# A change to a kernel

A Trainium2 kernel in raw Bass. Each change is traced through the code before it is run; then its result is given, and at the end why.

## The inputs

From the reference program:

~~~python
kernel_name = 'mk_seq_postln_d1_jaxref_r4_f3a9bd'
_drawn_inputs = setup_inputs
def setup_inputs(seed: int=0):
    np.random.seed(seed)
    _w = jnp.asarray
    def _L0_attn_setup():
        import jax, jax.numpy as jnp
        import numpy as np
        B, L, D = (2, 512, 256)
        H = 16
        DH = D // H
        def rope_tables(seq_len, dim):
            inv_freq = 1.0 / 10000.0 ** (jnp.arange(0, dim, 2, dtype=jnp.float32) / dim)
            t = jnp.arange(seq_len, dtype=jnp.float32)
            freqs = jnp.outer(t, inv_freq)
            emb = jnp.concatenate([freqs, freqs], -1)
            return (jnp.cos(emb), jnp.sin(emb))
        def rotate_half(x):
            x1, x2 = (x[..., :x.shape[-1] // 2], x[..., x.shape[-1] // 2:])
            return jnp.concatenate([-x2, x1], axis=-1)
        key = jax.random.key(seed)
        k1, k2, k3 = jax.random.split(key, 3)
        x = jax.random.normal(k1, (B, L, D), dtype=jnp.float32)
        Wqkv = jax.random.normal(k2, (D, 3 * D), dtype=jnp.float32) / np.sqrt(D)
        Wo = jax.random.normal(k3, (D, D), dtype=jnp.float32) / np.sqrt(D)
        return {'x': x, 'Wqkv': Wqkv, 'Wo': Wo}
    _L0_attn_in = _L0_attn_setup()
    def _L0_ffn_setup():
        import jax, jax.numpy as jnp
        import numpy as np
        D, H, O, E, TOPK = (256, 1024, 256, 8, 2)
        B, S = (4, 256)
        key = jax.random.key(seed)
        ks = jax.random.split(key, 12)
        std = 0.02
        return {'hidden_states': jax.random.normal(ks[0], (B, S, D), dtype=jnp.float32), 'norm_weight': jnp.ones((D,), dtype=jnp.float32), 'router_w': jax.random.normal(ks[1], (E, D), dtype=jnp.float32) * std, 'sw1': jax.random.normal(ks[2], (D, H), dtype=jnp.float32) * (1.0 / np.sqrt(D)), 'sb1': jnp.zeros((H,), dtype=jnp.float32), 'sw2': jax.random.normal(ks[3], (H, O), dtype=jnp.float32) * (1.0 / np.sqrt(H)), 'sb2': jnp.zeros((O,), dtype=jnp.float32), 'ew1': jax.random.normal(ks[4], (E, D, H), dtype=jnp.float32) * (1.0 / np.sqrt(D)), 'eb1': jnp.zeros((E, H), dtype=jnp.float32), 'ew2': jax.random.normal(ks[5], (E, H, O), dtype=jnp.float32) * (1.0 / np.sqrt(H)), 'eb2': jnp.zeros((E, O), dtype=jnp.float32)}
    _L0_ffn_in = _L0_ffn_setup()
    _d = {'L0_attn_x': _L0_attn_in['x'], 'L0_attn_Wqkv': _L0_attn_in['Wqkv'], 'L0_attn_Wo': _L0_attn_in['Wo'], 'L0_ffn_norm_weight': _L0_ffn_in['norm_weight'], 'L0_ffn_router_w': _L0_ffn_in['router_w'], 'L0_ffn_sw1': _L0_ffn_in['sw1'], 'L0_ffn_sb1': _L0_ffn_in['sb1'], 'L0_ffn_sw2': _L0_ffn_in['sw2'], 'L0_ffn_sb2': _L0_ffn_in['sb2'], 'L0_ffn_ew1': _L0_ffn_in['ew1'], 'L0_ffn_eb1': _L0_ffn_in['eb1'], 'L0_ffn_ew2': _L0_ffn_in['ew2'], 'L0_ffn_eb2': _L0_ffn_in['eb2']}
    _x0 = _d['L0_attn_x']
    _d['L0_attn_x'] = jax.random.normal(jax.random.fold_in(jax.random.key(seed), 1), (8, 512, 256), dtype=_x0.dtype)
    del _x0
    return _d
def setup_inputs(seed=0):
    import zlib
    import numpy as np
    out = dict(_drawn_inputs(seed))
    spreads = {'L0_ffn_norm_weight': (1.0, 0.2),
     'L0_ffn_sb1': (0.0, 0.1),
     'L0_ffn_sb2': (0.0, 0.1),
     'L0_ffn_eb1': (0.0, 0.1),
     'L0_ffn_eb2': (0.0, 0.1)}
    factors = {}
    for name, (base, spread) in spreads.items():
        noise = np.random.default_rng([zlib.crc32(name.encode()), seed]).standard_normal(out[name].shape)
        drawn = base * np.exp(spread * noise) if base else spread * noise
        out[name] = jnp.asarray(drawn.astype(out[name].dtype))
    for name, factor in factors.items():
        out[name] = (out[name] * factor).astype(out[name].dtype)
    return out
~~~

## The kernel

This version passes the check below. Parts that the changes do not touch are left out, as marked.

~~~python
from contextlib import ExitStack
import concourse.bass as bass
from concourse import mybir
import numpy as np
F32 = mybir.dt.float32
F32R = mybir.dt.float32r
BF16 = mybir.dt.bfloat16
U32 = mybir.dt.uint32
I32 = mybir.dt.int32
ALU = mybir.AluOpType
ACT = mybir.ActivationFunctionType
AX_X = mybir.AxisListType.X
P = 128
class Steps:
    def __init__(self, nc, ctx, tag):
        self.nc, self.ctx, self.tag = nc, ctx, tag
    def sb(self, name, shape, dt):
        return self.ctx.enter_context(self.nc.sbuf_tensor(f"{self.tag}_{name}", shape, dt))
    def ps(self, name, shape, dt):
# ... lines 20 to 26 stand in the diff
    B = T // L
    NT = L // P
    DC = D // P
    G = 4
    HG = H // G
    U = G * NT
# ... lines 33 to 41 left out
    QK_LEAD, V_LEAD = 6, 4
# ... lines 43 to 52 left out
    with ExitStack() as ctx:
        a = Steps(nc, ctx, "att")
        w = a.sb("w", [P, DC, 3 * D], F32)
        cos = a.sb("cos", [P, NT, DH], F32)
        sin = a.sb("sin", [P, NT, DH], F32)
        xt = a.sb("xt", [P, 2, DC, L], F32)
        wh = a.sb("wh", [P, DC, 3 * D], F32R)
        wl = a.sb("wl", [P, DC, 3 * D], F32R)
        xh = a.sb("xh", [P, 2, DC, L], F32R)
        xl = a.sb("xl", [P, 2, DC, L], F32R)
# ... lines 63 to 86 left out
        s_w = a.sem("w_loaded")
# ... lines 88 to 143 left out
        block = ctx.enter_context(nc.Block())
        @block.sync
        def _(sp):
            x_seq = xT.rearrange("(c p) (b l) -> b p c l", p=P, l=L)
            out_seq = attn_out.rearrange("(b t p) d -> b p t d", t=NT, p=P)
            sp.dma_start(w[:, :, :], Wqkv.rearrange("(c p) n -> p c n", p=P)).then_inc(s_w, 16)
            sp.dma_start(xt[:, 0, :, :], x_seq[0]).then_inc(s_x[0], 16)
            sp.dma_start(cos[:, :, :], rope_cos).then_inc(s_tab, 16)
            sp.dma_start(sin[:, :, :], rope_sin).then_inc(s_tab, 16)
            sp.dma_start(xt[:, 1, :, :], x_seq[1]).then_inc(s_x[1], 16)
            sp.wait_ge(s_init, 5)
            slots = slots_x.rearrange("(p r) d -> p (r d)", p=P)
            zeroed = 0
            for c in range(0, slots.shape[1], zero.shape[1]):
# ... lines 158 to 163 stand in the diff
                    sp.dma_start(xt[:, k, :, :], x_seq[bass.ds(2 + k + i * 2, 1)].rearrange("o p c l -> p (o c) l")).then_inc(s_x[k], 16)
                    sp.wait_ge(s_onrm, HG * (k + 1) + i * (2 * HG))
                    sp.dma_start(out_seq[bass.ds(k + i * 2, 1)].rearrange("o p t d -> p (o t) d"), ob[:, k, :, :]).then_inc(s_ost[k], 16)
            for k in range(2):
                sp.wait_ge(s_onrm, HG * (B - 1 + k))
# ... lines 169 to 173 left out
        def _(pool):
# ... lines 175 to 210 left out
        def _(pe):
# ... lines 212 to 242 left out
            def take_psX(p, use, it):
                if it is not None:
                    last = {QK: (s_mev, 2 * p + 2, 2), OUT: (s_qrd, p + QK_LEAD + 1, 1), VALUE: (s_onrm, p, 1),
                            MAX0: (s_vev, p + V_LEAD + 1, 1), MAX1: (s_mev, 2 * p + 3, 2)}[use]
                    wait(pe, it, *last)
# ... lines 248 to 276 left out
            def project(tile, c, it, value):
# ... lines 278 to 283 left out
                rows = slice(t * P, (t + 1) * P)
                pe.matmul(o, xh[:, b % 2, c, rows], wh[:, c, cols], start=(c == 0), stop=False)
                pe.matmul(o, xh[:, b % 2, c, rows], wl[:, c, cols], start=False, stop=False)
                m = pe.matmul(o, xl[:, b % 2, c, rows], wh[:, c, cols], start=False, stop=(c == DC - 1))
                if c == DC - 1:
                    m.then_inc(s_vmm if value else s_qmm, 1)
            def period(p, it):
                for u in range(U):
# ... lines 292 to 307 left out
                    if u == PROJECT_V and valid(p + V_LEAD, NT * B):
                        for c in range(DC):
# ... lines 310 to 312 left out
        def _(act):
# ... lines 314 to 318 left out
            def copy_head(h, it):
                g = h // G
                wait(act, it, s_tmm, h + 1, G)
                act.activation(qk[0:KR, g % RING, h % G, :, :], psT[0:KR, :, :], ACT.Copy).then_inc(s_tev, 1)
            def copy_out(g, it):
                wait(act, it, s_pv, NT * (g + 1), NT)
                act.activation(oT[:, :], psV[:, :], ACT.Copy).then_inc(s_oev, 1)
            def copy_v(tile, it):
# ... lines 327 to 330 left out
                act.activation(V[:, b % 2, t, :, 0:DH], psX[:, 0:D].rearrange("p (h d) -> p h d", d=DH), ACT.Copy).then_inc(s_vev, 1)
            def spread(tile, it):
# ... lines 333 to 335 left out
                act.activation(q[:, :, 1:3, :], q[:, :, 0:1, :].to_broadcast([P, H, 2, DH]), ACT.Copy)
                act.activation(k[:, :, 3:6:2, :], k[:, :, 0:1, :].to_broadcast([P, H, 2, DH]), ACT.Copy)
                act.activation(q[:, :, 3, :], q[:, :, 4, :], ACT.Copy)
                act.activation(k[:, :, 1, :], k[:, :, 4, :], ACT.Copy).then_inc(s_stk, 1)
            def x_hi(b, it):
# ... lines 341 to 343 left out
                act.activation(xh[:, b % 2], xt[:, b % 2], ACT.Copy).then_inc(s_xh, 1)
            act.wait_ge(s_w, 16)
            act.activation(wh[:, :, :], w[:, :, :], ACT.Copy).then_inc(s_wh, 1)
# ... lines 347 to 349 left out
            act.activation(qk[96:99, :, :, 1, :], zero[96:99, 0:L].unsqueeze(1).unsqueeze(1).to_broadcast([3, RING, G, L]),
                           ACT.Copy, bias=1.0).then_inc(s_const, 1)
# ... lines 352 to 369 left out
        def _(dve):
            LINKS = 4
            done = [0]
            def link(ins):
                ins.then_inc(s_dve, 1)
                done[0] += 1
# ... lines 376 to 400 left out
            def norm_out(g, k, it):
# ... lines 402 to 406 left out
                else:
# ... lines 408 to 414 left out
                    dve.tensor_tensor(ob[:, b % 2, :, hg * G * DH:(hg + 1) * G * DH].rearrange("p t (j d) -> p t j d", d=DH),
                                      o[:, :, 0:DH].rearrange("p (t j) d -> p t j d", j=G),
                                      rden[:, :].rearrange("p (t j) -> p t j", j=G).unsqueeze(3).to_broadcast([P, NT, G, DH]),
                                      ALU.mult).then_inc(s_onrm, 1)
            def rope(tile, k, it):
                b, t = tile // NT, tile % NT
                x, half = heads_of(psX), DH // 2
                def table(tb, c0, c1):
                    return tb[:, t, c0:c1].unsqueeze(1).to_broadcast([P, 2 * H, c1 - c0])
# ... lines 424 to 463 left out
                    if u in NORM_OUT and valid(p - 1, NG):
                        norm_out(p - 1, NORM_OUT.index(u), it)
                    if u == SPLIT_MAX and valid(p + 1, NG):
                        for k in range(4):
                            split_max(p + 1, k, it)
            def after_loop():
# ... lines 470 to 488 stand in the diff
        xr = a.sb("xr", [P, 2, NT, D], F32)
        aT = a.sb("aT", [P, 2, D], F32)
        y = a.sb("y", [P, 4, D], F32)
        st = a.sb("st", [P, 4, 6], F32)
        mv = a.sb("mv", [P, 4, 2], F32)
        sd = a.sb("sd", [P, 4, 4], F32)
        ms = a.sb("ms", [P, 4, 1], F32)
        sw = [a.sb(f"sw{i}", [P, SWP, 512], F32) for i in range(2)]
        psT = [a.ps(f"psT{i}", [P, 512], F32) for i in range(2)]
# ... lines 498 to 506 stand in the diff
        s_tcp = a.sem("attn_copied")
        s_prj = a.sem("projected")
        s_y = a.sem("residual_added")
        s_var = a.sem("variance")
        s_sd = a.sem("deviation")
# ... lines 512 to 516 left out
        s_row = a.sem("normed")
        s_ntr = a.sem("normed_turned")
        s_ncp = a.sem("normed_copied")
        s_log = a.sem("logits")
        s_lcp = a.sem("logits_copied")
        s_dve = a.sem("vector_chain")
# ... lines 523 to 538 stand in the diff
                        sp.dma_start(w[:, :, :].rearrange("p a b -> p (a b)").rearrange("p (c n) -> p c n", n=n),
                                     src.rearrange("(c p) n -> p c n", p=P)).then_inc(s_sw, 16)
                    sp.dma_start(m.sb1[:, :], sb1c).then_inc(s_sw, 16)
                    sp.dma_start(m.sb2[:, :], sb2.partition_broadcast(P)).then_inc(s_sw, 16)
        @block.gpsimd
        def _(pool):
# ... lines 545 to 553 left out
            pool.wait_ge(s_w, 48)
            pool.wait_ge(s_sw, 64)
            for i in range(TILES):
                pool.wait_ge(s_x1, i + 1)
                pool.tensor_tensor(rows[:, i, :], m.acc[:, i, :], nw[:, :], ALU.mult).then_inc(s_xw, 1)
# ... lines 559 to 569 left out
        def _(pe):
            pe.wait_ge(s_id, 2)
            pe.wait_ge(s_w, 48)
            for slot in range(SLOTS):
                turn, proj, norm, route = stages(slot, (0, 1, 6, 7))
                if turn is not None:
# ... lines 576 to 582 stand in the diff
                        ins = pe.transpose(psT[i % 2][:, c * P:(c + 1) * P], at[:, b % 2, t, c * P:(c + 1) * P], ident[:, :])
                    ins.then_inc(s_ttr, 1)
                if proj is not None:
                    i = proj
                    pe.wait_ge(s_tcp, i + 1)
                    if i >= 2:
                        pe.wait_ge(s_y, i - 1)
                    for c in range(DC):
                        ins = pe.matmul(psP[i % 2][:, 0:D], aT[:, i % 2, c * P:(c + 1) * P], wo[:, c, :],
                                        start=(c == 0), stop=(c == DC - 1))
                    ins.then_inc(s_prj, 1)
                if norm is not None:
                    i = norm
# ... lines 596 to 598 left out
                    for c in range(DC):
                        ins = pe.transpose(psN[i % 2][:, c * P:(c + 1) * P], rows[:, i, c * P:(c + 1) * P], ident[:, :])
                    ins.then_inc(s_ntr, 1)
                if route is not None:
# ... lines 603 to 606 left out
                    for c in range(DC):
                        ins = pe.matmul(psL[i % 2][:, 0:E], m.rowsT[:, c, i * P:(i + 1) * P], rw[:, c, :],
                                        start=(c == 0), stop=(c == DC - 1))
                    ins.then_inc(s_log, 1)
        @block.scalar
        def _(act):
            act.wait_ge(s_id, 4)
            for slot in range(SLOTS):
                turn, dev, rms, scale, norm, route = stages(slot, (0, 2, 3, 5, 6, 7))
                if turn is not None:
# ... lines 617 to 620 left out
                    act.activation(aT[:, i % 2, :], psT[i % 2][:, 0:D], ACT.Copy).then_inc(s_tcp, 1)
                if SPLIT_FROM <= slot < SPLIT_FROM + 4 * SWP and (slot - SPLIT_FROM) % 2 == 0:
                    q = (slot - SPLIT_FROM) // 2
                    act.wait_ge(s_sw, 64)
                    act.activation(m.sw_hi[q // SWP][:, q % SWP, :], sw[q // SWP][:, q % SWP, :], ACT.Copy).then_inc(s_swh, 1)
# ... lines 626 to 633 left out
                if scale is not None:
# ... lines 635 to 637 left out
                    act.activation(rows[:, i, :], rows[:, i, :], ACT.Identity, scale=sd[:, i % 4, 3:4]).then_inc(s_row, 1)
                if norm is not None:
                    i = norm
                    act.wait_ge(s_ntr, i + 1)
                    act.activation(m.rowsT[:, :, i * P:(i + 1) * P], psN[i % 2][:, 0:D].rearrange("p (c q) -> p c q", c=DC),
                                   ACT.Copy).then_inc(s_ncp, 1)
                if route is not None:
                    i = route
                    act.wait_ge(s_log, i + 1)
                    act.activation(m.logits[:, i, :], psL[i % 2][:, 0:E], ACT.Copy).then_inc(s_lcp, 1)
        @block.vector
        def _(dve):
            done = [0]
            def link(ins):
                ins.then_inc(s_dve, 1)
                done[0] += 1
                dve.wait_ge(s_dve, done[0])
            dve.wait_ge(s_w, 48)
            for slot in range(SLOTS):
# ... lines 657 to 664 left out
                                             ALU.mult, ALU.mult).then_inc(s_ms, 1)
                if rms is not None:
                    i = rms
                    dve.wait_ge(s_rms, i + 1)
                    dve.reciprocal(sd[:, i % 4, 3:4], sd[:, i % 4, 2:3]).then_inc(s_irms, 1)
                if proj is not None:
# ... lines 671 to 677 stand in the diff
                    link(dve.bn_stats(st[:, i % 4, :], y[:, i % 4, :]))
                    dve.bn_aggr(mv[:, i % 4, :], st[:, i % 4, :]).then_inc(s_var, 1)
class Nth:
    def __init__(self, k, it=None, base=0):
        self.k, self.it, self.base = k, it, base
        self.parity = k % 2
        self.n = k if it is None else k + it * 2
# ... lines 685 to 698 left out
class Shared:
    def __init__(self, a, m, first, buffers=1):
        self.m, self.first, self.buffers = m, first, buffers
        self.DC, self.D = m.rowsT.shape[1], m.acc.shape[2]
        self.HC = m.sb1.shape[1]
        self.BL = 2 * P
        self.xh = a.sb("xh", [P, 2, self.DC, self.BL], F32R)
        self.xl = a.sb("xl", [P, 2, self.DC, self.BL], F32R)
        self.h32 = a.sb("h32", [P, 4, self.BL], F32)
        self.hh = [a.sb(f"hh{i}", [P, self.HC, self.BL], F32R) for i in range(buffers)]
        self.hl = [a.sb(f"hl{i}", [P, self.HC, self.BL], F32R) for i in range(buffers)]
        self.psU = [a.ps(f"psU{i}", [P, 512], F32) for i in range(4)]
        self.psD = [a.ps(f"psD{i}", [P, 2, self.D], F32) for i in range(2)]
        self.rows_hi_ready, self.rows_lo_ready = a.sem("rows_hi"), a.sem("rows_lo")
        self.up_done = a.sem("up")
        self.hi_ready, self.lo_ready = a.sem("hidden_hi"), a.sem("hidden_lo")
        self.down_done = a.sem("down")
        self.added = a.sem("added")
# ... lines 717 to 719 left out
    def rows_of(self, n):
        return self.m.rowsT[:, :, bass.ds(n.n * self.BL + self.first * P, self.BL)]
    def rows_hi(self, act, n):
        n.wait(act, self.up_done, self.HC, -self.HC)
        act.activation(self.xh[:, n.parity], self.rows_of(n), ACT.Copy).then_inc(self.rows_hi_ready, 1)
# ... lines 725 to 728 left out
    def up(self, pe, n, first=0, last=None):
        hi, lo, x = self.m.sw1_hi, self.m.sw1_lo, n.parity
        n.wait(pe, self.rows_lo_ready, 1, 1)
        for h in range(first, last or self.HC):
            n.wait(pe, self.hi_ready, self.HC, h - 3)
            ps, cols = self.psU[h % 4][:, 0:self.BL], slice(h * P, (h + 1) * P)
            for c in range(self.DC):
                pe.matmul(ps, hi[:, c, cols], self.xh[:, x, c, :], start=(c == 0), stop=False)
                pe.matmul(ps, hi[:, c, cols], self.xl[:, x, c, :], start=False, stop=False)
                ins = pe.matmul(ps, lo[:, c, cols], self.xh[:, x, c, :], start=False, stop=(c == self.DC - 1))
            ins.then_inc(self.up_done, 1)
    def relu(self, act, n, h):
        n.wait(act, self.up_done, self.HC, h + 1)
        n.wait(act, self.lo_ready, self.HC, h - 3)
        src = self.psU[h % 4][:, 0:self.BL]
        act.activation(self.h32[:, h % 4, :], src, ACT.Relu, bias=self.m.sb1[:, h:h + 1])
        act.activation(self.hidden_of(n)[0][:, h, :], src, ACT.Relu, bias=self.m.sb1[:, h:h + 1]).then_inc(self.hi_ready, 1)
    def hidden_lo(self, eng, n, h):
        n.wait(eng, self.hi_ready, self.HC, h + 1)
# ... lines 748 to 750 left out
    def down(self, pe, n, part=0, parts=1):
        hi, lo = self.m.sw2_hi, self.m.sw2_lo
        hh, hl = self.hidden_of(n)
        steps = 2 * self.HC // parts
        if part == 0:
            n.wait(pe, self.added, 1, -1)
        for step in range(part * steps, (part + 1) * steps):
            r, h = divmod(step, self.HC)
            if r == 0:
                n.wait(pe, self.lo_ready, self.HC, h + 1)
            ps, rows = self.psD[n.parity][:, r, :], slice(r * P, (r + 1) * P)
            pe.matmul(ps, hh[:, h, rows], hi[:, h, :], start=(h == 0), stop=False)
            pe.matmul(ps, hh[:, h, rows], lo[:, h, :], start=False, stop=False)
            ins = pe.matmul(ps, hl[:, h, rows], hi[:, h, :], start=False, stop=(h == self.HC - 1))
        if part == parts - 1:
            ins.then_inc(self.down_done, 1)
    def add(self, dve, n):
# ... lines 768 to 774 stand in the diff
    POOLED = 2
    LT = m.list_tile
    NL = m.tile_expert.shape[1]
    MOST = TILES * P // LT
    with ExitStack() as ctx:
        a = Steps(nc, ctx, "shr")
        trs = a.sb("trs", [P, P], F32)
        ones = a.sb("ones", [P, P], F32)
        mk = a.sb("mk", [P, marks.shape[1]], F32)
# ... lines 784 to 787 left out
        top = a.sb("top", [P, 2, TILES], F32)
# ... lines 789 to 795 left out
        base = a.sb("base", [P, E], F32)
# ... lines 797 to 799 left out
        tef = a.sb("tef", [P, NL], F32)
        shared = Shared(a, m, 0)
        psR = a.ps("psR", [P, 512], F32)
        psC = a.ps("psC", [P, 512], F32)
        s_k = a.sem("constants")
        s_sig = a.sem("probabilities")
# ... lines 806 to 811 stand in the diff
        thr = mk[:, E:E + MOST]
        idx = mk[:, E + MOST:E + MOST + NL]
        first = mk[:, E + MOST + NL:E + MOST + NL + TILES]
        assert marks.shape[1] == E + MOST + NL + TILES
        block = ctx.enter_context(nc.Block())
        @block.sync
# ... lines 818 to 823 stand in the diff
            with eng.Fori(1, NB // 2 - 1) as it:
                for k in range(2):
                    blocks(Nth(k, it))
            for n in range(NB - 2, NB):
                blocks(Nth(n))
        @block.tensor
        def _(pe):
# ... lines 831 to 841 left out
        def _(act):
            def do(n):
                for h in range(shared.HC):
# ... lines 845 to 851 left out
        def _(dve):
            done = [0]
            def link(ins):
                ins.then_inc(s_dve, 1)
                done[0] += 1
                dve.wait_ge(s_dve, done[0])
            def over_experts(v):
                return v.unsqueeze(2).to_broadcast([P, TILES, E])
            def over_tiles(v):
                return v.unsqueeze(1).to_broadcast([P, TILES, E])
# ... lines 862 to 867 left out
            def choose():
# ... lines 869 to 879 left out
                link(dve.tensor_tensor(m.gate[:, :, :], top[:, :, :], den[:, :].unsqueeze(1).to_broadcast([P, 2, TILES]), ALU.mult))
            def place():
                dve.wait_ge(s_rank, 1)
                link(dve.tensor_copy(tot[:, :, :], psC[:, 0:TILES * E].rearrange("p (t e) -> p e t", e=E)))
                for e in range(E):
                    link(dve.tensor_tensor_scan(cum[:, e, :], first, tot[:, e, :], 0.0, ALU.mult, ALU.add))
                link(dve.tensor_tensor(over[:, :, :], cum[:, :, TILES - 1:TILES].to_broadcast([P, E, MOST]),
                                       thr.unsqueeze(1).to_broadcast([P, E, MOST]), ALU.is_gt))
                link(dve.reduce_sum(nb[:, :], over[:, :, :], AX_X))
                link(dve.tensor_tensor_scan(cb[:, :], first[:, 0:E], nb[:, :], 0.0, ALU.mult, ALU.add))
# ... lines 890 to 895 left out
                for k in range(2):
                    link(dve.tensor_tensor(key[:, :, :], pos[:, :, :], oh[:, k, :, :], ALU.mult))
                    link(dve.reduce_sum(spot[:, k, :], key[:, :, :], AX_X))
                dve.tensor_copy(m.slot[:, :, :], spot[:, :, :]).then_inc(s_slot, 1)
                link(dve.tensor_tensor(past[:, :, :], idx.unsqueeze(2).to_broadcast([P, NL, E]),
# ... lines 901 to 907 stand in the diff
            def do(n, also=None):
                for h in range(shared.HC):
                    shared.hidden_lo(dve, n, h)
                    if also:
                        also(h)
# ... lines 913 to 929 left out
        def _(pool):
            for n in range(POOLED):
                for h in range(shared.HC):
                    shared.hidden_lo(pool, Nth(n), h)
            pool.wait_ge(s_slot, 1)
            for i in range(TILES):
                for k in range(2):
# ... lines 937 to 944 stand in the diff
    RT = LT // P
    WP = 4
    HP = HC // WP
# ... lines 948 to 958 stand in the diff
        w2l = a.sb("w2l", [P, HC, D], F32R)
        xs = a.sb("xs", [P, 2, RT, D], F32)
        xh = a.sb("xh", [P, 2, DC, LT], F32R)
        xl = a.sb("xl", [P, 2, DC, LT], F32R)
        h32 = a.sb("h32", [P, 4, LT], F32)
        hh = a.sb("hh", [P, HC, LT], F32R)
        hl = a.sb("hl", [P, HC, LT], F32R)
        ys = a.sb("ys", [P, 2, RT, D], F32)
        psT = a.ps("psT", [P, 512], F32)
        psU = [a.ps(f"psU{i}", [P, 512], F32) for i in range(4)]
# ... lines 969 to 976 stand in the diff
        s_w2h, s_w2l = a.sem("w2_hi"), a.sem("w2_lo")
        s_up = a.sem("up")
        s_rel = a.sem("relu")
        s_hh, s_hl = a.sem("hidden_hi"), a.sem("hidden_lo")
        s_dn = a.sem("down")
        s_y = a.sem("outputs")
        s_st = [a.sem(f"stored{i}") for i in range(2)]
        x_tile = slots_x.rearrange("(n r p) d -> n p r d", r=RT, p=P)
        y_tile = slots_y.rearrange("(n r p) d -> n p r d", r=RT, p=P)
        def w1_piece(t, q):
            return t[:, :, q * HP * P:(q + 1) * HP * P]
        def w2_piece(t, q):
            return t[:, q * HP:(q + 1) * HP, :]
        class Tile:
            def __init__(self, k, it, base=0):
                self.k, self.it, self.base = k, it, base
                self.j = k + 2 * base if it is None else k + 2 * base + it * 2
                self.first = it is None and base == 0
# ... lines 995 to 1018 left out
        def after(t):
            if t.k == 0:
                return Tile(1, t.it, t.base)
            return Tile(0, t.it, t.base + 1)
        block = ctx.enter_context(nc.Block())
        @block.sync
# ... lines 1025 to 1041 stand in the diff
            pool.memset(ident[:, :], 0.0).then_inc(s_id, 1)
            pool.wait_ge(s_id, 1)
            pool.affine_select(out=ident[:, :], in_=ident[:, :], compare_op=ALU.not_equal, fill=1.0,
                               base=0, pattern=[[-1, P]], channel_multiplier=1).then_inc(s_id, 1)
            def store(k, j):
                pool.dma_start(y_tile[bass.ds(j, 1)].rearrange("o p r d -> p (o r) d"), ys[:, k]).then_inc(s_st[k], 16)
# ... lines 1048 to 1054 stand in the diff
            run(pool, tile)
            for k in range(2):
                pool.wait_ge(s_st[k], 16 * ((NL + 1 - k) // 2))
        @block.tensor
        def _(pe):
            pe.wait_ge(s_id, 2)
            def turn(t):
                t.wait_pair(pe, s_x, 16, 16)
                t.wait(pe, s_xl, 1, 0)
                for r in range(RT):
                    for c in range(DC):
                        ins = pe.transpose(psT[:, c * LT + r * P:c * LT + (r + 1) * P], xs[:, t.k, r, c * P:(c + 1) * P], ident[:, :])
                ins.then_inc(s_tr, 1)
            def tile(t):
                k = t.k
                t.wait(pe, s_xl, 1, 1)
                for h in range(HC):
                    if h % HP == 0:
                        t.wait(pe, s_w1l, WP, h // HP + 1)
                    t.wait(pe, s_rel, HC, h - 3)
                    ps, cols = psU[h % 4][:, 0:LT], slice(h * P, (h + 1) * P)
                    for c in range(DC):
                        pe.matmul(ps, w1h[:, c, cols], xh[:, k, c, :], start=(c == 0), stop=False)
                        pe.matmul(ps, w1h[:, c, cols], xl[:, k, c, :], start=False, stop=False)
                        ins = pe.matmul(ps, w1l[:, c, cols], xh[:, k, c, :], start=False, stop=(c == DC - 1))
# ... lines 1080 to 1082 left out
                for r in range(RT):
                    t.wait(pe, s_y, RT, r - 1)
                    for h in range(HC):
                        if r == 0:
                            t.wait(pe, s_hl, HC, h + 1)
                            if h % HP == 0:
                                t.wait(pe, s_w2l, WP, h // HP + 1)
                        ps, rows = psD[r][:, 0:D], slice(r * P, (r + 1) * P)
                        pe.matmul(ps, hh[:, h, rows], w2h[:, h, :], start=(h == 0), stop=False)
                        pe.matmul(ps, hh[:, h, rows], w2l[:, h, :], start=False, stop=False)
                        ins = pe.matmul(ps, hl[:, h, rows], w2h[:, h, :], start=False, stop=(h == HC - 1))
# ... lines 1094 to 1097 left out
        def _(act):
            def rows_hi(t):
                t.wait(act, s_tr, 1, 1)
                t.wait(act, s_up, HC, -HC)
                act.activation(xh[:, t.k], psT[:, :].rearrange("p (c r) -> p c r", c=DC), ACT.Copy).then_inc(s_xh, 1)
            def w1_hi(t, q):
# ... lines 1104 to 1115 stand in the diff
                act.activation(h32[:, h % 4, :], psU[h % 4][:, 0:LT], ACT.Relu, bias=b1[:, t.k, h:h + 1]).then_inc(s_rel, 1)
            def tile(t):
                for h in range(HC):
                    relu(t, h)
                    if h % 2 == 0:
                        w2_hi(t, h // 2)
# ... lines 1122 to 1128 left out
            run(act, tile)
        @block.vector
        def _(dve):
            def rows_lo(t):
                t.wait(dve, s_xh, 1, 1)
                dve.tensor_tensor(xl[:, t.k], psT[:, :].rearrange("p (c r) -> p c r", c=DC), xh[:, t.k].bitcast(F32),
# ... lines 1135 to 1141 stand in the diff
                dve.tensor_copy(hh[:, h, :], h32[:, h % 4, :]).then_inc(s_hh, 1)
            def split_hidden_lo(t, h):
                t.wait(dve, s_hh, HC, h + 1)
                dve.tensor_tensor(hl[:, h, :], h32[:, h % 4, :], hh[:, h, :].bitcast(F32), ALU.subtract).then_inc(s_hl, 1)
            def output(t, r):
                if r == 0:
                    t.wait_pair(dve, s_w2, 32, 32)
                    t.wait_pair(dve, s_st, 16, 0)
                t.wait(dve, s_dn, RT, r + 1)
                dve.tensor_tensor(ys[:, t.k, r, :], psD[r][:, 0:D], b2[:, t.k, :], ALU.add).then_inc(s_y, 1)
            def tile(t):
                for h in range(HC):
# ... lines 1154 to 1168 left out
def combine(nc, slots_y, out, m):
    T, D = out.shape
    TILES = T // P
    R, RG = 8, 8
    NB = TILES // 2 - m.early_blocks
    with ExitStack() as ctx:
        a = Steps(nc, ctx, "out")
# ... lines 1176 to 1192 left out
        block = ctx.enter_context(nc.Block())
        @block.gpsimd
        def _(pool):
            for i in range(TILES):
                if i >= RG:
                    pool.wait_ge(s_y, i - RG + 1)
                for k in range(2):
                    pool.indirect_dma_start(g[:, i % RG, k, :], None, slots_y,
                                            bass.IndirectOffsetOnAxis(ap=m.slot[:, k, i:i + 1], axis=0)).then_inc(s_g[i % RG], 16)
        @block.vector
        def _(dve):
            done = [0]
            def link(ins):
                ins.then_inc(s_dve, 1)
                done[0] += 1
                dve.wait_ge(s_dve, done[0])
            dve.memset(eps[:, :], 1e-5).then_inc(s_eps, 1)
            shared.rows_lo(dve, Nth(0))
            for slot in range(TILES + 2):
                if slot < TILES:
# ... lines 1213 to 1216 left out
                    if i >= shared.first:
                        Nth((i - shared.first) // 2).wait(dve, shared.added, 1, 1)
# ... lines 1219 to 1229 left out
                n, h = divmod(2 * (slot - 1), shared.HC)
# ... lines 1231 to 1238 left out
        def _(pe):
# ... lines 1240 to 1246 left out
        def _(act):
            shared.rows_hi(act, Nth(0))
            act.wait_ge(s_eps, 1)
            for slot in range(TILES + 3):
                n, h = divmod(2 * slot, shared.HC)
# ... lines 1252 to 1268 left out
        def _(sp):
# ... lines 1270 to 1274 left out
class Carried:
    def __init__(self, nc, ctx, T, D, E, HID, list_tile):
        a = Steps(nc, ctx, "all")
        n = T // P
        self.list_tile = list_tile
        lists = (2 * T + E * (list_tile - 1)) // list_tile
        self.early_blocks = EARLY_BLOCKS
        self.acc = a.sb("acc", [P, n, D], F32)
        self.rowsT = a.sb("rowsT", [P, D // P, T], F32)
        self.sw_hi = [a.sb(f"sw{i + 1}_hi", [P, D // P * HID // 512, 512], F32R) for i in range(2)]
        self.sw_lo = [a.sb(f"sw{i + 1}_lo", [P, D // P * HID // 512, 512], F32R) for i in range(2)]
        for i, cols in enumerate((HID, D)):
            for part, t in (("hi", self.sw_hi[i]), ("lo", self.sw_lo[i])):
                v = t[:, :, :].rearrange("p a b -> p (a b)").rearrange("p (c n) -> p c n", n=cols)
                if i == 0 and part == "hi":
                    self.sw1_hi = v
                elif i == 0:
                    self.sw1_lo = v
                elif part == "hi":
                    self.sw2_hi = v
                else:
                    self.sw2_lo = v
        self.sb1 = a.sb("sb1", [P, HID // P], F32)
        self.sb2 = a.sb("sb2", [P, D], F32)
        self.logits = a.sb("logits", [P, n, E], F32)
        self.gate = a.sb("gate", [P, 2, n], F32)
        self.slot = a.sb("slot", [P, 2, n], U32)
        self.tile_expert = a.sb("tile_expert", [P, lists], I32)
def layer(nc, x, xT, Wqkv, rope_cos, rope_sin, Wo, norm_w, router_wT, sw1, sb1c, sw2, sb2,
          ew1, eb1c, ew2, eb2, tri, marks, out):
    T, D = x.shape
    E = ew1.shape[0]
    LT = 256
    slots = (2 * T + E * (LT - 1)) // LT * LT
# ... lines 1309 to 1321 stand in the diff
    import concourse.bacc as bacc
    from concourse.bass_utils import run_bass_kernel_spmd
    x = np.asarray(L0_attn_x)
    B, L, D = x.shape
    T = B * L
    x2 = np.ascontiguousarray(x.reshape(T, D))
    E, _, HID = L0_ffn_ew1.shape
# ... lines 1329 to 1335 left out
    tri = np.triu(np.ones((P, P), np.float32), 1)
    lists = (2 * T + E * (LT - 1)) // LT
    marks = np.concatenate([
        np.arange(E, 0, -1), LT * np.arange(T // LT), np.arange(lists), np.arange(T // P) > 0,
    ]).astype(np.float32)
    marks = np.ascontiguousarray(np.broadcast_to(marks, (P, marks.size)))
    arrays = {
        "x": x2,
        "xT": np.ascontiguousarray(x2.T),
        "Wqkv": np.asarray(L0_attn_Wqkv),
        "rope_cos": by_tile(np.cos(angles)),
        "rope_sin": by_tile(np.sin(angles) * signs),
        "Wo": np.asarray(L0_attn_Wo),
        "norm_w": np.asarray(L0_ffn_norm_weight),
        "router_wT": np.ascontiguousarray(np.asarray(L0_ffn_router_w).T),
        "sw1": np.asarray(L0_ffn_sw1),
        "sb1c": np.ascontiguousarray(np.asarray(L0_ffn_sb1).reshape(HID // P, P).T),
        "sw2": np.asarray(L0_ffn_sw2),
        "sb2": np.asarray(L0_ffn_sb2),
        "ew1": np.asarray(L0_ffn_ew1),
        "eb1c": np.ascontiguousarray(np.asarray(L0_ffn_eb1).reshape(E, HID // P, P).transpose(0, 2, 1)),
        "ew2": np.asarray(L0_ffn_ew2),
        "eb2": np.asarray(L0_ffn_eb2),
        "tri": tri,
        "marks": marks,
    }
    nc = bacc.Bacc("TRN2", target_bir_lowering=False, num_devices=1)
    args = [nc.dram_tensor(n, v.shape, mybir.dt.from_np(v.dtype), kind="ExternalInput").ap() for n, v in arrays.items()]
    out = nc.dram_tensor("out", (T, D), F32, kind="ExternalOutput").ap()
# ... lines 1365 to 1367 left out
~~~

## The check

Each version is built for the chip and then run in the instruction-level simulator with its race detector on. The run must end, and the outputs must be finite and agree with the reference within bounds. A version can fail by a data race, a semaphore race, a deadlock, NaN or inf, wrong values, a read of memory that it has not written, or a refusal by the build. The simulator fills memory that was never written with NaN and refuses most reads of bytes that still belong to an earlier tile.

## Change 1, to the kernel above

~~~diff
--- before.py
+++ after.py
@@ -20,7 +20,7 @@
         return self.ctx.enter_context(self.nc.psum_tensor(f"{self.tag}_{name}", shape, dt))
     def sem(self, name):
         return self.ctx.enter_context(self.nc.semaphore(f"{self.tag}_{name}"))
-def attention(nc, xT, Wqkv, rope_cos, rope_sin, attn_out, slots_x):
+def attention(nc, xT, Wqkv, rope_cos, rope_sin, attn_out, slots_x, norm):
     D, T = xT.shape
     DH, L = rope_cos.shape[2], P * rope_cos.shape[1]
     H = D // DH
@@ -158,6 +158,7 @@
                 n = min(zero.shape[1], slots.shape[1] - c)
                 sp.dma_start(slots[:, c:c + n], zero[:, 0:n]).then_inc(s_zero, 16)
                 zeroed += 16
+            norm.load(sp)
             with sp.Fori(0, B // 2 - 1) as i:
                 for k in range(2):
                     sp.wait_ge(s_xl, k + 1 + i * 2)
@@ -470,19 +471,31 @@
                 done[0] += LINKS * BODY * (PASSES - 1)
             groups(dve, period, after_loop)
 EARLY_BLOCKS = 10
-def norm_and_route(nc, x, attn, Wo, norm_w, router_wT, sw1, sb1c, sw2, sb2, rows, m):
-    T, D = x.shape
+class NormWeights:
+    def __init__(self, nc, ctx, Wo, norm_w, router_wT):
+        a = Steps(nc, ctx, "pre")
+        D, E = router_wT.shape
+        self.wo = a.sb("wo", [P, D // P, D], F32)
+        self.rw = a.sb("rw", [P, D // P, E], F32)
+        self.nw = a.sb("nw", [P, D], F32)
+        self.s_w = a.sem("weights")
+        self.sources = Wo, norm_w, router_wT
+    def load(self, sp):
+        Wo, norm_w, router_wT = self.sources
+        sp.dma_start(self.wo[:, :, :], Wo.rearrange("(c p) n -> p c n", p=P)).then_inc(self.s_w, 16)
+        sp.dma_start(self.rw[:, :, :], router_wT.rearrange("(c p) e -> p c e", p=P)).then_inc(self.s_w, 16)
+        sp.dma_start(self.nw[:, :], norm_w.partition_broadcast(P)).then_inc(self.s_w, 16)
+def norm_and_route(nc, x, attn, sw1, sb1c, sw2, sb2, rows, given, m):
+    T, D = attn.shape
     DC, NT = D // P, 4
-    E = router_wT.shape[1]
+    wo, rw, nw, s_w = given.wo, given.rw, given.nw, given.s_w
+    E = rw.shape[2]
     NB = T // (NT * P)
     TILES = NB * NT
     SWP = DC * sw1.shape[1] // 512
     SPLIT_FROM = 6
     with ExitStack() as ctx:
         a = Steps(nc, ctx, "nrm")
-        wo = a.sb("wo", [P, DC, D], F32)
-        rw = a.sb("rw", [P, DC, E], F32)
-        nw = a.sb("nw", [P, D], F32)
         ident = a.sb("ident", [P, P], F32)
         eps = a.sb("eps", [P, 2], F32)
         at = a.sb("at", [P, 2, NT, D], F32)
@@ -498,9 +511,9 @@
         psP = [a.ps(f"psP{i}", [P, 512], F32) for i in range(2)]
         psN = [a.ps(f"psN{i}", [P, 512], F32) for i in range(2)]
         psL = [a.ps(f"psL{i}", [P, 512], F32) for i in range(2)]
-        s_w = a.sem("weights")
         s_sw = a.sem("shared_weights")
         s_swh, s_swl = a.sem("shared_hi"), a.sem("shared_lo")
+        s_xr = [a.sem(f"residual_loaded{i}") for i in range(2)]
         s_in = [a.sem(f"rows_loaded{i}") for i in range(2)]
         s_id = a.sem("identity")
         s_ttr = a.sem("attn_turned")
@@ -523,16 +536,13 @@
         block = ctx.enter_context(nc.Block())
         @block.sync
         def _(sp):
-            sp.dma_start(wo[:, :, :], Wo.rearrange("(c p) n -> p c n", p=P)).then_inc(s_w, 16)
-            sp.dma_start(rw[:, :, :], router_wT.rearrange("(c p) e -> p c e", p=P)).then_inc(s_w, 16)
-            sp.dma_start(nw[:, :], norm_w.partition_broadcast(P)).then_inc(s_w, 16)
+            x_blk = x.rearrange("(b t p) d -> b p t d", t=NT, p=P)
             a_blk = attn.rearrange("(b t p) d -> b p t d", t=NT, p=P)
-            x_blk = x.rearrange("(b t p) d -> b p t d", t=NT, p=P)
             for b in range(NB):
                 if b >= 2:
                     sp.wait_ge(s_y, NT * (b - 1))
                 sp.dma_start(at[:, b % 2], a_blk[b]).then_inc(s_in[b % 2], 16)
-                sp.dma_start(xr[:, b % 2], x_blk[b]).then_inc(s_in[b % 2], 16)
+                sp.dma_start(xr[:, b % 2], x_blk[b]).then_inc(s_xr[b % 2], 16)
                 if b == 1:
                     for w, src in ((sw[0], sw1), (sw[1], sw2)):
                         n = src.shape[1]
@@ -576,7 +586,7 @@
                     i = turn
                     b, t = i // NT, i % NT
                     if t == 0:
-                        pe.wait_ge(s_in[b % 2], 32 * (b // 2 + 1))
+                        pe.wait_ge(s_in[b % 2], 16 * (b // 2 + 1))
                     if i >= 2:
                         pe.wait_ge(s_tcp, i - 1)
                     for c in range(DC):
@@ -671,7 +681,7 @@
                     i = proj
                     b, t = i // NT, i % NT
                     if t == 0:
-                        dve.wait_ge(s_in[b % 2], 32 * (b // 2 + 1))
+                        dve.wait_ge(s_xr[b % 2], 16 * (b // 2 + 1))
                     dve.wait_ge(s_prj, i + 1)
                     dve.tensor_tensor(y[:, i % 4, :], psP[i % 2][:, 0:D], xr[:, b % 2, t, :], ALU.add).then_inc(s_y, 1)
                     dve.wait_ge(s_y, i + 1)
@@ -768,7 +778,7 @@
         n.wait(dve, self.down_done, 1, 1)
         acc = self.m.acc[:, bass.ds(n.n * 2 + self.first, 2), :]
         dve.tensor_tensor(acc, self.psD[n.parity][:, :, :], acc, ALU.add).then_inc(self.added, 1)
-def shared_and_dispatch(nc, tri, marks, slots_x, rows, m):
+def shared_and_dispatch(nc, tri, marks, slots_x, rows, weights, m):
     TILES, E = m.logits.shape[1], m.logits.shape[2]
     NB = m.early_blocks
     RANK_AFTER = 1
@@ -806,6 +816,7 @@
         s_both = a.sem("experts_marked")
         s_rank = a.sem("ranks")
         s_slot = a.sem("slots")
+        s_tile = a.sem("tile_experts")
         s_sc = a.sem("rows_scattered")
         s_dve = a.sem("vector_chain")
         rev = mk[:, 0:E]
@@ -818,6 +829,8 @@
         def _(sp):
             sp.dma_start(mk[:, :], marks).then_inc(s_k, 16)
             sp.dma_start(trs[:, :], tri).then_inc(s_k, 16)
+            sp.wait_ge(s_tile, 1)
+            weights.load_first(sp, m)
         def run(eng, blocks):
             for n in range(POOLED):
                 blocks(Nth(n))
@@ -901,7 +914,7 @@
                                        cb[:, :].unsqueeze(1).to_broadcast([P, NL, E]), ALU.is_ge))
                 link(dve.reduce_sum(tef[:, :], past[:, :, :], AX_X))
                 link(dve.tensor_scalar(tef[:, :], tef[:, :], float(E - 1), None, ALU.min))
-                link(dve.tensor_copy(m.tile_expert[:, :], tef[:, :]))
+                dve.tensor_copy(m.tile_expert[:, :], tef[:, :]).then_inc(s_tile, 1)
             def add_bias(part):
                 some = m.acc[:, part * TILES // 16:(part + 1) * TILES // 16, :]
                 link(dve.tensor_tensor(some, some, m.sb2[:, :].unsqueeze(1).to_broadcast([P, TILES // 16, m.sb2.shape[1]]), ALU.add))
@@ -937,8 +950,38 @@
                     pool.indirect_dma_start(slots_x, bass.IndirectOffsetOnAxis(ap=m.slot[:, k, i:i + 1], axis=0),
                                             rows[:, i, :], None).then_inc(s_sc, 16)
             pool.wait_ge(s_sc, 16 * 2 * TILES)
-def experts(nc, slots_x, ew1, eb1c, ew2, eb2, slots_y, m):
-    E, D, HID = ew1.shape
+class ExpertWeights:
+    def __init__(self, nc, ctx, ew1, eb1c, ew2, eb2):
+        a = Steps(nc, ctx, "ew")
+        E, D, HID = ew1.shape
+        self.last = E - 1
+        self.w1 = [a.sb("w1_0", [P, D // P, HID], F32)]
+        self.w2 = [a.sb("w2_0", [P, HID // P, D], F32)]
+        self.b1 = a.sb("b1", [P, 2, HID // P], F32)
+        self.b2 = a.sb("b2", [P, 2, D], F32)
+        self.s_w1 = [a.sem(f"w1_loaded{i}") for i in range(2)]
+        self.s_w2 = [a.sem(f"w2_loaded{i}") for i in range(2)]
+        self.sources = ew1, eb1c, ew2, eb2
+    def add_second(self, a):
+        for w in (self.w1, self.w2):
+            w.append(a.sb(f"w{len(w)}_{w[0].shape[1]}", [P, w[0].shape[1], w[0].shape[2]], F32))
+    def load_w1(self, sp, k, e):
+        src = self.sources[0]
+        sp.dma_start(self.w1[k][:, :, :], src[bass.ds(e, 1)].rearrange("o (c p) h -> p (o c) h", p=P)).then_inc(self.s_w1[k], 16)
+    def load_b1(self, sp, k, e):
+        sp.dma_start(self.b1[:, k, :], self.sources[1][bass.ds(e, 1)].rearrange("o p h -> p (o h)")).then_inc(self.s_w1[k], 16)
+    def load_w2(self, sp, k, e):
+        src = self.sources[2]
+        sp.dma_start(self.w2[k][:, :, :], src[bass.ds(e, 1)].rearrange("o (c p) d -> p (o c) d", p=P)).then_inc(self.s_w2[k], 16)
+    def load_b2(self, sp, k, e):
+        sp.dma_start(self.b2[:, k, :], self.sources[3][bass.ds(e, 1), :].to_broadcast([P, self.b2.shape[2]])).then_inc(self.s_w2[k], 16)
+    def load_first(self, sp, m):
+        e = sp.value_load(m.tile_expert[0:1, 0:1], min_val=0, max_val=self.last)
+        for load in (self.load_w1, self.load_b1, self.load_w2, self.load_b2):
+            load(sp, 0, e)
+def experts(nc, slots_x, weights, slots_y, m):
+    w1, w2, b1, b2, s_w1, s_w2 = weights.w1, weights.w2, weights.b1, weights.b2, weights.s_w1, weights.s_w2
+    D, HID = slots_x.shape[1], w1[0].shape[2]
     DC, HC = D // P, HID // P
     LT = m.list_tile
     NL = m.tile_expert.shape[1]
@@ -948,11 +991,8 @@
     assert NL % 2 == 1 and RT * D == 512 and RT == 2
     with ExitStack() as ctx:
         a = Steps(nc, ctx, "exp")
+        weights.add_second(a)
         ident = a.sb("ident", [P, P], F32)
-        w1 = a.sb("w1", [P, 2, DC, HID], F32)
-        w2 = a.sb("w2", [P, 2, HC, D], F32)
-        b1 = a.sb("b1", [P, 2, HC], F32)
-        b2 = a.sb("b2", [P, 2, D], F32)
         w1h = a.sb("w1h", [P, DC, HID], F32R)
         w1l = a.sb("w1l", [P, DC, HID], F32R)
         w2h = a.sb("w2h", [P, HC, D], F32R)
@@ -969,8 +1009,6 @@
         psD = [a.ps(f"psD{i}", [P, 512], F32) for i in range(RT)]
         s_id = a.sem("identity")
         s_x = [a.sem(f"rows_loaded{i}") for i in range(2)]
-        s_w1 = [a.sem(f"w1_loaded{i}") for i in range(2)]
-        s_w2 = [a.sem(f"w2_loaded{i}") for i in range(2)]
         s_tr = a.sem("rows_turned")
         s_xh, s_xl = a.sem("rows_hi"), a.sem("rows_lo")
         s_w1h, s_w1l = a.sem("w1_hi"), a.sem("w1_lo")
@@ -1025,17 +1063,19 @@
         def _(sp):
             def tile(t):
                 k, j = t.k, t.j
-                e = sp.value_load(m.tile_expert[0:1, bass.ds(j, 1)], min_val=0, max_val=E - 1)
                 t.wait(sp, s_tr, 1, -1)
                 sp.dma_start(xs[:, k], x_tile[bass.ds(j, 1)].rearrange("o p r d -> p (o r) d")).then_inc(s_x[k], 16)
+                if t.first and k == 0:
+                    return
+                e = sp.value_load(m.tile_expert[0:1, bass.ds(j, 1)], min_val=0, max_val=weights.last)
                 t.wait(sp, s_w1l, WP, -WP)
-                sp.dma_start(w1[:, k], ew1[bass.ds(e, 1)].rearrange("o (c p) h -> p (o c) h", p=P)).then_inc(s_w1[k], 16)
+                weights.load_w1(sp, k, e)
                 t.wait(sp, s_rel, HC, -HC)
-                sp.dma_start(b1[:, k, :], eb1c[bass.ds(e, 1)].rearrange("o p h -> p (o h)")).then_inc(s_w1[k], 16)
+                weights.load_b1(sp, k, e)
                 t.wait(sp, s_w2l, WP, -WP)
-                sp.dma_start(w2[:, k], ew2[bass.ds(e, 1)].rearrange("o (c p) d -> p (o c) d", p=P)).then_inc(s_w2[k], 16)
+                weights.load_w2(sp, k, e)
                 t.wait(sp, s_y, RT, -RT)
-                sp.dma_start(b2[:, k, :], eb2[bass.ds(e, 1), :].to_broadcast([P, D])).then_inc(s_w2[k], 16)
+                weights.load_b2(sp, k, e)
             run(sp, tile)
         @block.gpsimd
         def _(pool):
@@ -1048,7 +1088,7 @@
             def tile(t):
                 for q in range(WP):
                     t.wait(pool, s_w2h, WP, q + 1)
-                    pool.tensor_tensor(w2_piece(w2l, q), w2_piece(w2[:, t.k], q), w2_piece(w2h, q).bitcast(F32),
+                    pool.tensor_tensor(w2_piece(w2l, q), w2_piece(w2[t.k], q), w2_piece(w2h, q).bitcast(F32),
                                        ALU.subtract).then_inc(s_w2l, 1)
                 t.wait(pool, s_y, RT, RT)
                 store(t.k, t.j)
@@ -1104,12 +1144,12 @@
                 if q == 0:
                     t.wait_pair(act, s_w1, 32, 32)
                 t.wait(act, s_up, HC, (q + 1) * HP - HC)
-                act.activation(w1_piece(w1h, q), w1_piece(w1[:, t.k], q), ACT.Copy).then_inc(s_w1h, 1)
+                act.activation(w1_piece(w1h, q), w1_piece(w1[t.k], q), ACT.Copy).then_inc(s_w1h, 1)
             def w2_hi(t, q):
                 if q == 0:
                     t.wait_pair(act, s_w2, 32, 32)
                     t.wait(act, s_dn, RT, 0)
-                act.activation(w2_piece(w2h, q), w2_piece(w2[:, t.k], q), ACT.Copy).then_inc(s_w2h, 1)
+                act.activation(w2_piece(w2h, q), w2_piece(w2[t.k], q), ACT.Copy).then_inc(s_w2h, 1)
             def relu(t, h):
                 t.wait(act, s_up, HC, h + 1)
                 t.wait(act, s_hl, HC, h - 3)
@@ -1135,7 +1175,7 @@
                                   ALU.subtract).then_inc(s_xl, 1)
             def w1_lo(t, q):
                 t.wait(dve, s_w1h, WP, q + 1)
-                dve.tensor_tensor(w1_piece(w1l, q), w1_piece(w1[:, t.k], q), w1_piece(w1h, q).bitcast(F32),
+                dve.tensor_tensor(w1_piece(w1l, q), w1_piece(w1[t.k], q), w1_piece(w1h, q).bitcast(F32),
                                   ALU.subtract).then_inc(s_w1l, 1)
             def split_hidden(t, h):
                 t.wait(dve, s_rel, HC, h + 1)
@@ -1309,13 +1349,15 @@
     attn = nc.dram_tensor("attn_rows", (T, D), F32, kind="Internal").ap()
     slots_x = nc.dram_tensor("slots_x", (slots, D), F32, kind="Internal").ap()
     slots_y = nc.dram_tensor("slots_y", (slots, D), F32, kind="Internal").ap()
-    attention(nc, xT, Wqkv, rope_cos, rope_sin, attn, slots_x)
     with ExitStack() as ctx:
+        given = NormWeights(nc, ctx, Wo, norm_w, router_wT)
+        attention(nc, xT, Wqkv, rope_cos, rope_sin, attn, slots_x, given)
         m = Carried(nc, ctx, T, D, E, sw1.shape[1], LT)
+        weights = ExpertWeights(nc, ctx, ew1, eb1c, ew2, eb2)
         with nc.sbuf_tensor("all_rows", [P, T // P, D], F32) as rows:
-            norm_and_route(nc, x, attn, Wo, norm_w, router_wT, sw1, sb1c, sw2, sb2, rows, m)
-            shared_and_dispatch(nc, tri, marks, slots_x, rows, m)
-        experts(nc, slots_x, ew1, eb1c, ew2, eb2, slots_y, m)
+            norm_and_route(nc, x, attn, sw1, sb1c, sw2, sb2, rows, given, m)
+            shared_and_dispatch(nc, tri, marks, slots_x, rows, weights, m)
+        experts(nc, slots_x, weights, slots_y, m)
         combine(nc, slots_y, out, m)
 def kernel(L0_attn_x, L0_attn_Wqkv, L0_attn_Wo, L0_ffn_norm_weight, L0_ffn_router_w, L0_ffn_sw1, L0_ffn_sb1,
            L0_ffn_sw2, L0_ffn_sb2, L0_ffn_ew1, L0_ffn_eb1, L0_ffn_ew2, L0_ffn_eb2):
~~~

### Trace

1. The diff, hunk by hunk:
   - `attention` gains `norm`; SP issues `norm.load(sp)` after the zeroing DMAs and before its `Fori`.
   - `NormWeights` holds `wo`, `rw`, `nw` and `s_w` at layer level; `norm_and_route` takes them as `given`.
   - `s_in` is split: `at` increments `s_in`, `xr` increments the new `s_xr`. PE waits on `s_in` and DVE on `s_xr`, both in multiples of 16.
   - `shared_and_dispatch` gains `s_tile`. Its SP waits for it and calls `weights.load_first`. The `tile_expert` copy drops its `link`.
   - `ExpertWeights` holds buffer 0 of w1 and w2, all of b1 and b2, `s_w1` and `s_w2`; `add_second` creates buffer 1 inside `experts`.
   - In `experts`, SP's tile 0 loads only `xs`; `w1[:, t.k]` becomes `w1[t.k]`, and likewise for w2.
   - `layer` allocates in a new order.

2. Do `wo`, `rw` and `nw` arrive before use? `load` issues three DMAs, each adding 16 to `self.s_w`, so 48 in all. `norm_and_route` binds `s_w = given.s_w`, and PE, Pool and DVE each carry `wait_ge(s_w, 48)`. `wo` and `rw` are read by PE matmuls and `nw` by Pool's multiply. The Trainium skill's DMA page says only the full increments mean that data has landed; 48 is the full sum of all three. The buffers and semaphore belong to the layer's `ctx`, entered before `attention`, so neither is released with attention's stack. Closed by those three waits.

3. Does the `s_in` split lose an order?
   - First trip, b=0: `at` brings `s_in[0]` to 16 and `xr` brings `s_xr[0]` to 16. PE at i=0 waits for 16·(0+1)=16, DVE for 16.
   - b=1 uses the odd semaphores, again at 16.
   - b=2: SP waits `s_y >= 4`, and PE and DVE wait for 32. The last, b=7 (T=4096, NB=8), waits `s_y >= 24` and expects 16·4=64 on index 1; four loads of odd b give 64.

4. May `at[:, 0]` be overwritten while PE still reads it? `s_y >= 4` counts the adds of tiles 0 to 3. Each add waits `s_prj`, each projection waits `s_tcp`, and each copy follows the turn, so block 0's transposes have finished. `xr` is read by that same DVE add, whose completion is the increment. Both `at` and `xr` are covered.

5. Can a later increment satisfy an earlier wait? Block 2's load of `s_in[0]` is issued after `s_y >= 4`, downstream of PE's wait for 16. For `s_xr[0]` the DVE wait precedes the adds that raise `s_y`. No ambiguity arises. Lines 617-620 and 657-664 are left out; the printed readers of `at` and `xr` are only PE and DVE, and both waits were changed.

6. Is `tile_expert` complete when SP reads it? `dve.tensor_copy(m.tile_expert...).then_inc(s_tile, 1)` increments on completion, and SP has `wait_ge(s_tile, 1)` before `value_load`. The copy's input `tef` comes from a preceding `link`, which waits. The removed link also removes its count: `done[0]` and `s_dve` both fall by one, so later links stay consistent. No printed later instruction writes `tef` or reads `tile_expert` on DVE. The call of `place` is in omitted lines.

7. Can SP's wait deadlock? SP issues `mk` and `trs` before waiting, so `s_k` can complete. `place` needs `s_rank`, and no printed part of that chain needs SP again. Nothing in that block waits for `load_first`. It closes on SP's issue order.

8. Are the first expert's weights loaded once, into the right buffer? `load_first` calls four loads with k=0: w1 and b1 give `s_w1[0]` 32, w2 and b2 give `s_w2[0]` 32. In `experts`, `if t.first and k == 0: return` skips precisely those four. `first` needs `it is None and base == 0`, and then j = k + 2·base = 0, so only tile 0 can return. Consumers use `wait_pair(act, s_w1, 32, 32)` and `wait_pair(act, s_w2, 32, 32)`, and DVE's `output` also waits `s_w2`. The totals per buffer are as before.

9. Is a buffer reused too early? Tile 1 writes buffer 1, which nothing has used. Tile 2 reloads w1[0] after `t.wait(sp, s_w1l, WP, -WP)`, b1 after `s_rel`, w2 after `s_w2l` and b2 after `s_y`; all four waits remain. The waits skipped for tile 0 guard a predecessor that does not exist. `value_load` now follows the `s_tr` wait, but `e` is still computed before its use. The expert buffers were allocated before `rows`, so the early DMAs cannot fall on `rows` or `shr` buffers.

10. Names and shapes: `add_second` makes `exp_w1_2` from w1 (shape[1]=2) and `exp_w1_8` from w2 (shape[1]=8); they differ. `w1 = weights.w1` is bound earlier, but the list itself is appended to, so `w1[1]` exists. `w1_piece` slices a [128, 2, 1024] tensor and `w2_piece` a [128, 8, 256] one. Engine operands keep their partitions, dtypes and shapes. `E` vanishes from `experts`, and its printed use became `weights.last`, 7.

11. Does `experts` still fit? Bytes per partition:
    - Carried: acc 32768, rowsT 32768, four shared weights 32768, sb1 32, sb2 1024, logits 1024, gate 256, slot 256, tile_expert 39·4=156: 101052.
    - NormWeights: 2048+64+1024=3136.
    - ExpertWeights: 8192+8192+64+2048=18496.
    - `exp`: second buffers 16384, ident 512, w1h/w1l 16384, w2h/w2l 16384, xs/xh/xl/h32 16384, hh/hl 16384, ys 4096: 86528.
    
    The total is 209212. The skill's SBUF page gives about 208 KiB usable, 212992, leaving 3780 bytes. It fits, though narrowly.

12. Other phases: `nrm` holds 155452 with `rows`, plus at/xr 16384, aT 2048, y 4096, sw 16384 and about 1 KiB of small tiles: near 195400. `shr` adds 28672 for `Shared` and small tables to 155452, well below. Attention grows by 3136, its total not formable. `combine` grows by 21632; with Carried it is 122684 before `Shared` and its 16384-byte `g`. Lines 1176-1192 are left out, so that sum stays open, as the largest unresolved growth.

13. Weighing: every new semaphore has matching counts, and every moved DMA has a destination that outlives its block. The riskiest new access is the prefetch of expert weights in the earlier block, closed by `sp.wait_ge(s_tile, 1)` on the index and `wait_pair(..., 32, 32)` on the data. The remaining risk is space in `combine` or `experts`, where a refusal would come first. The forecast is a pass.

Verdict before the run: it passes the check (chance of passing: 83 in 100).

### Result

The version passed the check.

## Why change 1 passed

A near version was refused by the build:

~~~text
AssertionError: ran out of SBUF while allocating tensor exp_hl (dt.float32r[128, 8, 256]); need 8192B, have 7712B (base=221632, top=229344)
  line 1413, in kernel: layer(nc, *args, out)
  line 1366, in layer: experts(nc, slots_x, weights, slots_y, m)
  line 1011, in experts: hl = a.sb("hl", [P, HC, LT], F32R)
  line 18, in sb: return self.ctx.enter_context(self.nc.sbuf_tensor(f"{self.tag}_{name}", shape, dt))
~~~

From that version to this one (the hunks that bear on the fault; 6 others are left out):

~~~diff
--- before.py
+++ after.py
@@ -480,22 +479,15 @@
         self.rw = a.sb("rw", [P, D // P, E], F32)
         self.nw = a.sb("nw", [P, D], F32)
-        self.xr = a.sb("xr", [P, 2, NORM_TILES, D], F32)
         self.s_w = a.sem("weights")
-        self.s_xr = [a.sem(f"residual_loaded{i}") for i in range(2)]
-        self.x_blk = x.rearrange("(b t p) d -> b p t d", t=NORM_TILES, p=P)
         self.sources = Wo, norm_w, router_wT
-    def load_rows(self, sp, b):
-        sp.dma_start(self.xr[:, b % 2], self.x_blk[b]).then_inc(self.s_xr[b % 2], 16)
-    def load_first(self, sp):
+    def load(self, sp):
         Wo, norm_w, router_wT = self.sources
         sp.dma_start(self.wo[:, :, :], Wo.rearrange("(c p) n -> p c n", p=P)).then_inc(self.s_w, 16)
         sp.dma_start(self.rw[:, :, :], router_wT.rearrange("(c p) e -> p c e", p=P)).then_inc(self.s_w, 16)
         sp.dma_start(self.nw[:, :], norm_w.partition_broadcast(P)).then_inc(self.s_w, 16)
-        for b in range(2):
-            self.load_rows(sp, b)
-def norm_and_route(nc, attn, sw1, sb1c, sw2, sb2, rows, given, m):
+def norm_and_route(nc, x, attn, sw1, sb1c, sw2, sb2, rows, given, m):
     T, D = attn.shape
-    DC, NT = D // P, NORM_TILES
-    wo, rw, nw, xr, s_w = given.wo, given.rw, given.nw, given.xr, given.s_w
+    DC, NT = D // P, 4
+    wo, rw, nw, s_w = given.wo, given.rw, given.nw, given.s_w
     E = rw.shape[2]
     NB = T // (NT * P)
@@ -508,4 +500,5 @@
         eps = a.sb("eps", [P, 2], F32)
         at = a.sb("at", [P, 2, NT, D], F32)
+        xr = a.sb("xr", [P, 2, NT, D], F32)
         aT = a.sb("aT", [P, 2, D], F32)
         y = a.sb("y", [P, 4, D], F32)
@@ -1357,10 +1351,10 @@
     slots_y = nc.dram_tensor("slots_y", (slots, D), F32, kind="Internal").ap()
     with ExitStack() as ctx:
-        given = NormInputs(nc, ctx, x, Wo, norm_w, router_wT)
+        given = NormWeights(nc, ctx, Wo, norm_w, router_wT)
         attention(nc, xT, Wqkv, rope_cos, rope_sin, attn, slots_x, given)
         m = Carried(nc, ctx, T, D, E, sw1.shape[1], LT)
         weights = ExpertWeights(nc, ctx, ew1, eb1c, ew2, eb2)
         with nc.sbuf_tensor("all_rows", [P, T // P, D], F32) as rows:
-            norm_and_route(nc, attn, sw1, sb1c, sw2, sb2, rows, given, m)
+            norm_and_route(nc, x, attn, sw1, sb1c, sw2, sb2, rows, given, m)
             shared_and_dispatch(nc, tri, marks, slots_x, rows, weights, m)
         experts(nc, slots_x, weights, slots_y, m)
~~~

The tightest place is SBUF space in `experts`. `NormWeights` and `ExpertWeights` are entered on the layer's `ctx`, so their bytes stay allocated there beside everything `exp` allocates. The line that keeps it inside is `xr = a.sb("xr", [P, 2, NT, D], F32)` in `norm_and_route`: its `ExitStack` frees the buffer before `experts` begins.

The near version held it instead as `self.xr = a.sb("xr", [P, 2, NORM_TILES, D], F32)` in the layer-wide object, 2·4·256·4 = 8192 bytes per partition. The message stops at `exp_hl`: 8192 needed, 7712 left. With those 8192 bytes gone, the base before `hl` is 213440, after it 221632, and after `ys` (4096) 225728, against `top=229344`: 3616 bytes to spare, derived from the message and the printed shapes. The rule, that live tensors must fit below the top, comes from the message.

The early loads hold by `sp.wait_ge(s_tile, 1)` before `load_first` reads the index. Buffer 0 lies below `rows`, outside the memory that later blocks reuse. In `experts`, `if t.first and k == 0: return` keeps the four loads from being issued twice.

On a chip. No chip run of this version is shown, and a pass in the simulator leaves that open.

The trace in hindsight. Step 11 decided it: its sum of 209212 bytes recounts exactly. Its 3780 spare bytes were worked from the nominal limit of about 208 KiB; the message's base and top give 3616, the same verdict. Step 12 left attention and `combine` open because lines are left out. The pass settles both, and the near version had already got through attention with 8192 bytes more. Steps 5, 6 and 7 rested partly on left-out lines (other readers of `at` and `xr`, the call of `place`, the increment of `s_rank`), and the pass shows no fault there in the simulator.

To carry over. When a prefetch moves buffers to a longer-lived scope, add up the bytes of every later phase that now shares SBUF with them, and keep a buffer that only one phase uses in that phase's own stack.
